# A change to a kernel

A Trainium2 kernel in Tile. Each change is traced through the code before it is run; then its result is given, and at the end why.

## The inputs

From the reference program:

~~~python
kernel_name = 'mk_gnn_ffn_d4_gnn_r16_cf23c2'
~~~

The reference program's inputs, by name, type and shape:

~~~text
x: float32 [625, 512]
src: int32 [10000]
dst: int32 [10000]
edge_weight: float32 [10000]
L0_gnn_W: float32 [512, 512]
L0_gnn_b: float32 [512]
L0_ffn_ln1_g: float32 [512]
L0_ffn_ln1_b: float32 [512]
L0_ffn_Wq: float32 [512, 512]
L0_ffn_bq: float32 [512]
L0_ffn_Wk: float32 [512, 512]
L0_ffn_bk: float32 [512]
L0_ffn_Wv: float32 [512, 512]
L0_ffn_bv: float32 [512]
L0_ffn_Wo: float32 [512, 512]
L0_ffn_bo: float32 [512]
L0_ffn_gate_W: float32 [512, 8]
L0_ffn_gate_b: float32 [8]
L0_ffn_W1: float32 [8, 512, 2048]
L0_ffn_b1: float32 [8, 2048]
L0_ffn_W2: float32 [8, 2048, 512]
L0_ffn_b2: float32 [8, 512]
L1_gnn_W: float32 [512, 512]
L1_gnn_b: float32 [512]
L1_ffn_ln_g: float32 [512]
L1_ffn_ln_b: float32 [512]
L1_ffn_wg_group: float32 [512, 4]
L1_ffn_wg_inner: float32 [4, 512, 8]
L1_ffn_W1: float32 [4, 8, 512, 128]
L1_ffn_b1: float32 [4, 8, 128]
L1_ffn_W2: float32 [4, 8, 128, 512]
L1_ffn_b2: float32 [4, 8, 512]
L1_ffn_gln_g: float32 [4, 512]
L1_ffn_gln_b: float32 [4, 512]
L2_gnn_gate_W: float32 [512, 4]
L2_gnn_gate_b: float32 [4]
L2_gnn_Wl: float32 [4, 2, 512, 512]
L2_gnn_bl: float32 [4, 2, 512]
L2_gnn_Wr: float32 [4, 2, 512, 512]
L2_ffn_W_ih: float32 [4, 2048, 512]
L2_ffn_W_hh: float32 [4, 2048, 512]
L2_ffn_b_ih: float32 [4, 2048]
L2_ffn_b_hh: float32 [4, 2048]
L2_ffn_W_sel: float32 [4, 1536]
L2_ffn_b_sel: float32 [4]
L3_gnn_W1: float32 [512, 1024]
L3_gnn_b1: float32 [1024]
L3_gnn_W2: float32 [1024, 512]
L3_gnn_b2: float32 [512]
L3_ffn_pos_w: float32 [512, 1, 3]
L3_ffn_pos_b: float32 [512]
L3_ffn_qkv_w: float32 [1536, 512]
L3_ffn_qkv_b: float32 [1536]
L3_ffn_wo_w: float32 [512, 512]
L3_ffn_wo_b: float32 [512]
~~~

## The kernel

This version passes the check below. Parts that the changes do not touch are left out, as marked.

~~~python
from contextlib import ExitStack
import concourse.bass as bass
import concourse.tile as tile
from concourse import mybir
from concourse.bass import ds
from concourse._compat import with_exitstack
F32 = mybir.dt.float32
F16 = mybir.dt.float16
BF16 = mybir.dt.bfloat16
I32 = mybir.dt.int32
U32 = mybir.dt.uint32
U16 = mybir.dt.uint16
AF = mybir.ActivationFunctionType
ALU = mybir.AluOpType
AX = mybir.AxisListType
ET = mybir.EngineType
PSUM = bass.MemoryType.PSUM
DRAM = bass.MemoryType.DRAM
N, D, P, NT = 625, 512, 125, 5
KC = D // 128
HALVES = ((0, 313), (313, 312))
EDGES = 10000
EC = EDGES // P
CAP = 32
EPS = 1e-5
NEG = -3.0e38
FAR = -1.0e30
HEADS = 8
STEPS = 25
BLOCKS = N // STEPS
# ... lines 31 to 37 stand in the diff
        nc = tc.nc
        pool = lambda name, bufs, **k: stack.enter_context(tc.tile_pool(name=name, bufs=bufs, **k))
        self.keep = pool("keep", 1)
        self.dram = pool("scratch", 1, space=DRAM)
        self.stack = stack
        self.open_mid("right")
        part = self.keep.tile([128, 1], F32, name="part")
        nc.gpsimd.iota(part, pattern=[[0, 1]], base=0, channel_multiplier=1,
                       allow_small_or_imprecise_dtypes=True)
        self.ident = self.keep.tile([128, 128], F32, name="ident")
        nc.vector.tensor_scalar(self.ident, self.iota[:, :128], part, None, op0=ALU.is_equal)
        self.ones = self.keep.tile([128, 128], F32, name="ones")
        nc.vector.memset(self.ones, 1.0)
        nc.sync.dma_start(self.x, ins["x"].rearrange("(t p) d -> p t d", p=P))
        self.graph = {
            k: self.dram.tile([P, NT, N], F32, name=f"graph_{k}") for k in ("weighted", "mean", "sym")
        }
    def open_mid(self, side):
        self.outer, self.inner = (self.stack.enter_context(ExitStack()) for _ in range(2))
        pool = lambda of, name, bufs: of.enter_context(self.tc.tile_pool(name=name + side, bufs=bufs, side=side))
        self.weights = pool(self.outer, "weights", 3)
        self.small = pool(self.outer, "small", 2)
        mid = pool(self.inner, "mid", 1)
        self.iota = mid.tile([128, N], F32, name="iota")
# ... lines 62 to 64 left out
    def weight(self, src, a, behind=None):
# ... lines 66 to 69 left out
        self.nc.sync.dma_start(v, src)
        return v
    def row_bcast(self, pool, src, n, name, bufs=None):
        t = pool.tile([128, n], F32, name=name, **({"bufs": bufs} if bufs else {}))
        self.nc.scalar.dma_start(t, bass.AP(tensor=src.tensor, offset=src.offset, ap=[[0, 128], [1, n]]))
        return t
    def columns(self, pool, ps, src, n, name):
        rows = self.small.tile([128, 128], F32, name="rows")
        self.nc.scalar.dma_start(rows[:n], src)
        return self.flip(pool, ps, rows, n, name)
    def flip(self, pool, ps, rows, n, name):
        pt = ps.tile([128, 512], F32, name="pt")
        self.nc.tensor.transpose(pt[:, :n], rows[:n], self.ident[:n, :n])
        t = pool.tile([128, n], F32, name=name)
        self.nc.vector.tensor_copy(t, pt[:, :n])
        return t
    def rsqrt(self, out, v, shape):
# ... lines 87 to 92 left out
        nc.vector.tensor_scalar(s, s, -0.5, 1.5, op0=ALU.mult, op1=ALU.add)
        nc.vector.tensor_mul(out, out, s)
    def layernorm(self, dst, src, g=None, b=None, st=None):
        nc = self.nc
        mv = self.small.tile([P, NT, 2], F32, name="ln_mv")
        if st is None:
            st = self.small.tile([P, NT, 6], F32, name="ln_st")
            for t in range(NT):
                nc.vector.bn_stats(st[:, t], src[:, t])
# ... lines 102 to 107 left out
        for t in range(NT):
            if g is None:
                nc.vector.tensor_scalar(dst[:, t], src[:, t], mv[:, t, 0:1], r[:, t:t + 1],
                                        op0=ALU.subtract, op1=ALU.mult)
            else:
                nc.vector.scalar_tensor_tensor(dst[:, t], src[:, t], mv[:, t, 0:1], g[:P], op0=ALU.subtract, op1=ALU.mult)
                nc.vector.scalar_tensor_tensor(dst[:, t], dst[:, t], r[:, t:t + 1], b[:P], op0=ALU.mult, op1=ALU.add)
    def feature_major(self, ps, dst, src):
        nc = self.nc
        for t in range(NT):
            pt = ps.tile([128, 512], F32, name="pt")
            for k in range(KC):
                nc.tensor.transpose(pt[:, k * P:(k + 1) * P], src[:, t, k * 128:(k + 1) * 128],
                                    self.ident[:P, :P])
            self.copy(t, dst[:, :, t * P:(t + 1) * P], pt[:, :KC * P].rearrange("p (k n) -> p k n", k=KC))
    def copy(self, turn, dst, src):
        if turn % 2:
            self.nc.scalar.copy(dst, src)
        else:
            self.nc.vector.tensor_copy(dst, src)
    def top8(self, values, n, pool):
        nc = self.nc
        mx = pool.tile([P, n, 8], F32, name="top_v")
        at = pool.tile([P, n, 8], U32, name="top_i")
        for i in range(n):
            nc.vector.max(mx[:, i], values[:, i])
            nc.vector.max_index(at[:, i], mx[:, i], values[:, i])
        atf = pool.tile([P, n, 8], F32, name="top_f")
        nc.vector.tensor_copy(atf, at)
        return mx, atf
    def one_hot(self, out, atf, i, weight, n):
# ... lines 139 to 141 left out
        nc.vector.tensor_tensor(out, out, weight.to_broadcast([P, n, 8]), ALU.mult)
# ... lines 143 to 150 left out
    def aggregate_T(self, ps, dst, m, h):
        for f in range(KC):
            for i, (n0, w) in enumerate(HALVES):
# ... lines 154 to 157 left out
                self.copy(i, dst[:, f, n0:n0 + w], pa[:, :w])
    def linear(self, out, xT, t, w, start=True, stop=True):
        k_n = w.shape[1]
        for k in range(k_n):
            self.nc.tensor.matmul(out, xT[:, k, t * P:(t + 1) * P], w[:, k, :],
                                  start=start and k == 0, stop=stop and k == k_n - 1)
    def linear_T(self, out, xT, n0, w, wt, c, start=True, stop=True):
        k_n = wt.shape[1]
        for k in range(k_n):
            self.nc.tensor.matmul(out, wt[:, k, c * 128:(c + 1) * 128], xT[:, k, n0:n0 + w],
                                  start=start and k == 0, stop=stop and k == k_n - 1)
    def attention(self, qT, kT, v, wo, scale, topk, finish):
# ... lines 170 to 172 left out
        with ExitStack() as st:
            E = st.enter_context
            work = E(tc.tile_pool(name="att", bufs=2))
# ... lines 176 to 187 left out
            def softmax(i):
# ... lines 189 to 205 left out
                if topk:
# ... lines 207 to 211 left out
                    for x in range(2):
                        nc.vector.scalar_tensor_tensor(p[:, x], rest[:, x], NEG, p[:, x], op0=ALU.is_equal,
                                                       op1=ALU.mult, accum_out=tot[:, x:x + 1])
                nc.vector.reciprocal(rt, tot)
                for x in range(2):
                    if topk or x:
                        nc.scalar.activation(p[:, x], p[:, x], AF.Copy, scale=rt[:, x:x + 1])
                    else:
                        nc.vector.tensor_scalar(p[:, x], p[:, x], rt[:, x:x + 1], None, op0=ALU.mult)
                state[i] = p
                yield
            def transposes(i, x):
# ... lines 224 to 226 left out
                pt = ps.tile([P, 512], F32, name="ptr")
                for k in range(NT):
                    nc.tensor.transpose(pt[:, k * P:(k + 1) * P] if k < 4 else rest_o[:P, x * 128:x * 128 + P],
                                        p[:, x, k * P:(k + 1) * P], self.ident[:P, :P])
                nc.scalar.copy(pT[:, x, :4], pt[:, :4 * P].rearrange("p (k n) -> p k n", k=4))
                if x:
                    dst, src = pT[:, :, 4], rest_o[:P, :256].rearrange("p (x n) -> p x n", x=2)[:, :, :P]
                    if topk:
                        nc.scalar.copy(dst, src)
                    else:
                        nc.vector.tensor_copy(dst, src)
            def pv(i):
                t, c = turns[i]
                _, pT = state.pop(i)
# ... lines 241 to 248 left out
                if topk:
                    nc.scalar.copy(oT[:, c], o)
# ... lines 251 to 281 left out
def graph_and_L0_gnn(C):
    nc, tc, I = C.nc, C.tc, C.ins
    W0, W1 = 512, N - 512
    with ExitStack() as st:
        E = st.enter_context
        pool = E(tc.tile_pool(name="g", bufs=1))
        T = lambda shape, name, dtype=F32: pool.tile(shape, dtype, name=name)
        ints = T([P, 2, EC], "edge_i", I32)
        nc.sync.dma_start(ints[:, 0], I["src"].rearrange("(p c) -> p c", p=P))
# ... lines 291 to 299 left out
        for k in range(2, NT):
            nc.vector.scalar_tensor_tensor(tile_of, ef[:, 0], float(P * k), tile_of, op0=ALU.is_ge, op1=ALU.add)
        nc.vector.scalar_tensor_tensor(place, tile_of, -float(P), ef[:, 0], op0=ALU.mult, op1=ALU.add)
        key = T([P, 3, EC], "key")
        above = T([P, 2, EC], "above")
        for i, bits in enumerate((17, 16)):
            nc.vector.tensor_scalar(above[:, i], C.iota[:P, :EC], 1.0, float(1 << bits), op0=ALU.add, op1=ALU.mult)
        nc.vector.scalar_tensor_tensor(key[:, 0], place, 1024.0, ef[:, 1], op0=ALU.mult, op1=ALU.add)
        nc.vector.tensor_add(key[:, 0], key[:, 0], above[:, 0])
        for i in range(2):
            nc.vector.tensor_tensor(key[:, 1 + i], ew.bitcast(U16)[:, i::2], above[:, 1], ALU.add)
# ... lines 311 to 319 left out
        def sort(t):
            left = [T([P, EC], f"left{t}{j}") for j in range(3)]
            rounds = CAP // 8
            def begin():
                for j in range(3):
                    nc.vector.scalar_tensor_tensor(left[j], tile_of, float(t), key[:, j], op0=ALU.is_equal, op1=ALU.mult)
# ... lines 326 to 330 left out
            def decode():
                nc.vector.scalar_tensor_tensor(late, left[0], 0.5, late, op0=ALU.is_ge, op1=ALU.add)
# ... lines 333 to 336 left out
                nc.vector.tensor_scalar(none[:, t], slots[:, t, 0], 1.0, -2000.0, op0=ALU.is_lt, op1=ALU.mult)
# ... lines 338 to 398 left out
        with tc.If(number > 0):
            with ExitStack() as st2:
# ... lines 401 to 404 left out
                nc.vector.scalar_tensor_tensor(source, ef[:, 0], 1.0, late, op0=ALU.add, op1=ALU.mult)
# ... lines 406 to 433 left out
        xT = T([128, KC, N], "xT")
# ... lines 435 to 438 left out
        def targets(n0, w_):
            pr = ps.tile([128, 512], F32, name="pt")
            for s in range(NT):
                nc.tensor.matmul(pr[:P, :w_], C.ones[:P, :P], count[:, s, n0:n0 + w_],
                                 start=s == 0, stop=s == NT - 1)
            nc.scalar.copy(drow[:, n0:n0 + w_], pr[:P, :w_])
# ... lines 445 to 450 left out
        def symmetric(m, t, sq, col, row):
            nc.vector.scalar_tensor_tensor(m[:, t], count[:, t], col[:, t:t + 1], row, op0=ALU.mult, op1=ALU.mult)
            diag = m[:, t, t * P:(t + 1) * P]
            nc.vector.scalar_tensor_tensor(diag, C.ident[:P, :P], sq[:, t:t + 1], diag, op0=ALU.mult, op1=ALU.add)
        ssq, tsq = T([P, NT], "ssq"), T([P, NT], "tsq")
        def source_row(t):
# ... lines 457 to 459 left out
            nc.vector.tensor_scalar(dg, C.ident[:P, :P], scol[:, t:t + 1], None, op0=ALU.mult)
            pr = ps.tile([128, 512], F32, name="pt")
            nc.tensor.matmul(pr[:P, :P], C.ones[:P, :P], dg, start=True, stop=True)
            nc.scalar.copy(srow[:, t * P:(t + 1) * P], pr[:P, :P])
# ... lines 464 to 466 left out
        def target_col():
            for t in range(NT):
                junk = C.small.tile([P, P], F32, name="junk")
                nc.vector.scalar_tensor_tensor(junk, C.ident[:P, :P], 1.0, trow[:, t * P:(t + 1) * P],
                                               op0=ALU.mult, op1=ALU.mult, accum_out=tcol[:, t:t + 1])
            nc.vector.tensor_mul(tsq, tcol, tcol)
        def turn(t):
            pt = ps.tile([128, 512], F32, name="pt")
            for k in range(KC):
                nc.tensor.transpose(pt[:, k * P:(k + 1) * P], xn[:, t, k * 128:(k + 1) * 128], C.ident[:P, :P])
            nc.scalar.copy(xT[:, :, t * P:(t + 1) * P], pt[:, :KC * P].rearrange("p (k n) -> p k n", k=KC))
        def hidden(t):
            ph = ps.tile([128, 512], F32, name="pt")
            C.linear(ph[:P], xT, t, w)
            nc.vector.tensor_add(h[:, t], ph[:P], bias[:P])
        C.stats = C.small.tile([P, NT, 6], F32, name="ln_st")
        def layer(t):
            po = ps.tile([128, 512], F32, name="pt")
            C.aggregate(po[:P], m0, t, h)
            nc.vector.scalar_tensor_tensor(C.x[:, t], po[:P], 0.0, C.x[:, t], op0=ALU.max, op1=ALU.add)
# ... lines 487 to 510 left out
def L0_ffn(C):
    nc, tc, I = C.nc, C.tc, C.ins
    E8, FF = 8, 2048
    W = lambda name: I["L0_ffn_" + name]
    with ExitStack() as st:
# ... lines 516 to 520 left out
        loaded = {}
        def load(upto):
            for key in parts[len(loaded):upto]:
                e, q, n = key
                src = W(n)[e, :, q * 512:(q + 1) * 512] if n == "W1" else W(n)[e, q * 512:(q + 1) * 512, :]
                w = ring.tile([128, KC, 512], F32, name="ring")
                nc.sync.dma_start(w, src.rearrange("(k p) n -> p k n", p=128))
                loaded[key] = w
        load(RING)
        C.layernorm(xn, C.x, st=C.stats)
        t_tok = pool.tile([P, NT, D], F32, name="t_tok")
        with ExitStack() as st2:
            apool = st2.enter_context(tc.tile_pool(name="aa", bufs=1))
# ... lines 534 to 536 left out
            with tc.tile_pool(name="a_ps", bufs=2, space=PSUM) as ps:
                xT = apool.tile([128, KC, N], F32, name="xT")
                C.feature_major(ps, xT, xn)
# ... lines 540 to 542 left out
                for dst, w, b in ((qT, "Wq", "bq"), (kT, "Wk", "bk")):
                    wt = C.weight(W(w).rearrange("(k p) n -> p k n", p=128), KC)
                    col = C.columns(pool, ps, W(b).rearrange("(c p) -> c p", p=128), KC, "col_" + b)
                    for c in range(KC):
                        for n0, n in HALVES:
                            pq = ps.tile([128, 512], F32, name="pq")
                            C.linear_T(pq[:, :n], xT, n0, n, wt, c)
# ... lines 550 to 553 left out
                for t in range(NT):
                    pv = ps.tile([P, D], F32, name="pv")
                    C.linear(pv, xT, t, wt)
# ... lines 557 to 569 left out
        sel = pool.tile([P, NT, E8], F32, name="sel")
        late = pool.tile([P, NT], F32, name="late")
        most = pool.tile([1, 1], I32, name="most")
        with ExitStack() as st2:
# ... lines 574 to 589 left out
            with tc.tile_pool(name="a_ps3", bufs=2, space=PSUM) as ps:
# ... lines 591 to 595 left out
                for t in range(NT):
                    C.linear(pg[:, t], tT, t, gw)
                pr = pool.tile([P, NT, E8], F32, name="probs")
                nc.vector.tensor_tensor(pr, pg, gb[:P, None, :].to_broadcast([P, NT, E8]), ALU.add)
                mx = pool.tile([P, NT], F32, name="gmax")
                nc.vector.reduce_max(mx, pr, axis=AX.X)
                nc.vector.tensor_tensor(pr, pr, mx[:, :, None].to_broadcast([P, NT, E8]), ALU.subtract)
                nc.scalar.activation(pr, pr, AF.Exp)
                nc.vector.reduce_sum(mx, pr, axis=AX.X)
                nc.vector.reciprocal(mx, mx)
                nc.vector.tensor_tensor(pr, pr, mx[:, :, None].to_broadcast([P, NT, E8]), ALU.mult)
                tv, tf = C.top8(pr, NT, pool)
# ... lines 608 to 620 left out
                nc.vector.scalar_tensor_tensor(slot, tf[:, :, 0], float(SLOTS), rk, op0=ALU.mult, op1=ALU.add)
                nc.vector.scalar_tensor_tensor(slot, late, float(2 * E8 * SLOTS), slot, op0=ALU.mult, op1=ALU.add)
                top = pool.tile([1, 1], F32, name="top")
                nc.vector.tensor_add(base[0:1, 0], base[0:1, NT - 1], pn[0:1, 1, NT - 1])
                nc.vector.reduce_max(top, base[0:1, 0], axis=AX.X)
                nc.vector.tensor_copy(most, top)
                nc.vector.tensor_mul(mx, gv, late)
                nc.vector.tensor_tensor(sel, oh, mx[:, :, None].to_broadcast([P, NT, E8]), ALU.mult)
                for t in range(NT):
                    nc.vector.tensor_scalar(G[:, t], slots, slot[:, t:t + 1], None, op0=ALU.is_equal)
                for h in range(E8 * SLOTS // 512):
                    for k in range(KC):
                        pt = ps.tile([128, 512], F32, name="pt")
                        for t in range(NT):
                            nc.tensor.matmul(pt, t_tok[:, t, k * 128:(k + 1) * 128], G[:, t, h * 512:(h + 1) * 512],
                                             start=t == 0, stop=t == NT - 1)
                        C.copy(k, xg[:, k, h * 512:(h + 1) * 512], pt)
                for t in range(NT):
                    dg = C.small.tile([P, P], F32, name="junk")
                    nc.vector.tensor_scalar(dg, C.ident[:P, :P], slot[:, t:t + 1], None, op0=ALU.mult)
                    pt = ps.tile([128, 512], F32, name="pt")
                    nc.tensor.matmul(pt[:, :P], C.ones[:P], dg, start=True, stop=True)
                    nc.vector.tensor_copy(srow[:, t * P:(t + 1) * P], pt[:, :P])
                b1 = C.columns(pool, ps, W("b1").rearrange("e (c p) -> (e c) p", p=128), 128, "b1")
            work = E2(tc.tile_pool(name="a_work", bufs=2))
# ... lines 646 to 650 left out
            def first(e, q):
                load(parts.index((e, q, "W1")) + 1 + RING)
                w1 = loaded[e, q, "W1"]
# ... lines 654 to 663 left out
            def second(e, q):
                load(parts.index((e, q, "W2")) + 1 + RING)
                hid, w2 = state[e, q], loaded[e, q, "W2"]
# ... lines 667 to 691 left out
            for t in range(NT):
                nc.vector.scalar_tensor_tensor(C.x[:, t], acc[t], gv[:, t:t + 1], C.x[:, t], op0=ALU.mult, op1=ALU.add)
        count = nc.values_load(most, min_val=0, max_val=N, skip_runtime_bounds_check_because="a number of nodes")
        with tc.If(count > SLOTS):
            L0_late(C, pool, tT, sel)
def L0_late(C, pool, tT, sel):
    nc, tc = C.nc, C.tc
    E8 = 8
    W = lambda name: C.ins["L0_ffn_" + name]
    with ExitStack() as st:
# ... lines 702 to 704 left out
        with tc.tile_pool(name="al_ps", bufs=2, space=PSUM) as ps:
# ... lines 706 to 708 left out
            for t in range(NT):
                pt = ps.tile([128, 512], F32, name="pt")
                nc.tensor.transpose(pt[:E8, :P], sel[:, t], C.ident[:P, :P])
                nc.vector.tensor_copy(selT[:, t], pt[:E8, :P])
# ... lines 713 to 719 left out
        for e in range(E8):
# ... lines 721 to 735 left out
            for t in range(NT):
                nc.vector.scalar_tensor_tensor(out[:, t], acc[t], sel[:, t, e:e + 1], out[:, t],
                                               op0=ALU.mult, op1=ALU.add)
        for t in range(NT):
            nc.vector.tensor_add(C.x[:, t], C.x[:, t], out[:, t])
def L1_gnn(C):
    nc, tc, I = C.nc, C.tc, C.ins
    with ExitStack() as st:
# ... lines 744 to 749 left out
        xT = pool.tile([128, KC, N], F32, name="xT")
        C.feature_major(ps, xT, xn)
# ... lines 752 to 754 left out
        for t in range(NT):
            ph = ps.tile([P, D], F32, name="ph")
            C.linear(ph, xT, t, w)
            C.copy(t, h[:, t], ph)
        for t in range(NT):
# ... lines 760 to 763 left out
            nc.vector.scalar_tensor_tensor(y, y, 0.0, xn[:, t], op0=ALU.max, op1=ALU.add)
            nc.gpsimd.tensor_add(C.x[:, t], C.x[:, t], y)
def L1_ffn(C):
    nc, tc, I = C.nc, C.tc, C.ins
    G, EX, NG = 4, 8, 5
    W = lambda name: I["L1_ffn_" + name]
    with ExitStack() as st:
# ... lines 771 to 777 left out
        lg = pool.tile([P, NT, NG, EX], F32, name="lg")
        nc.vector.memset(lg, FAR)
        with tc.tile_pool(name="c_ps", bufs=2, space=PSUM) as ps:
            xT = pool.tile([128, KC, N], F32, name="xT")
            C.feature_major(ps, xT, xin)
# ... lines 783 to 788 left out
            for t in range(NT):
                pg = ps.tile([P, G], F32, name="pg")
                C.linear(pg, xT, t, wg)
                nc.vector.tensor_copy(lg[:, t, G, :G], pg)
                pi = ps.tile([P, G * EX], F32, name="pi")
                C.linear(pi, zT, t, wi.rearrange("p k g e -> p k (g e)"))
                nc.vector.tensor_copy(lg[:, t, :G].rearrange("p g e -> p (g e)"), pi)
            b1 = C.columns(pool, ps, W("b1").rearrange("g e h -> (g e) h"), G * EX, "b1")
        n = NT * NG
        tv, tf = C.top8(lg.rearrange("p t g e -> p (t g) e"), n, pool)
# ... lines 799 to 823 left out
        with tc.tile_pool(name="c_ps1", bufs=2, space=PSUM) as ps:
            for t in range(NT):
                pt = ps.tile([128, 512], F32, name="pt")
                nc.tensor.transpose(pt[:, :P], wide[:, t].rearrange("p g e -> p (g e)"), C.ident[:P, :P])
                C.copy(t, gT[:, t * P:(t + 1) * P], pt[:, :P])
# ... lines 829 to 840 left out
        def first(g, ex):
# ... lines 842 to 849 left out
            src = gates[32 * g + ex:32 * g + ex + 1, :]
            nc.sync.dma_start(iw, bass.AP(tensor=src.tensor, offset=src.offset, ap=[[0, 128], [1, N]]))
# ... lines 852 to 870 left out
        def norm(g):
# ... lines 872 to 885 left out
            for t in range(NT):
                nc.vector.scalar_tensor_tensor(moe[:, t], moe[:, t], mv[:, t, 0:1], gg[:P], op0=ALU.subtract, op1=ALU.mult)
                nc.vector.scalar_tensor_tensor(C.x[:, t], moe[:, t], r[:, t:t + 1], C.x[:, t], op0=ALU.mult, op1=ALU.add)
# ... lines 889 to 894 left out
def L2_gnn(C):
    nc, tc, I = C.nc, C.tc, C.ins
    EX = 4
    W = lambda name: I["L2_gnn_" + name]
    with ExitStack() as st:
# ... lines 900 to 904 left out
        xT = pool.tile([128, KC, N], F32, name="xT")
        aT = pool.tile([128, KC, N], F32, name="aT")
        with tc.tile_pool(name="d_ps", bufs=2, space=PSUM) as ps:
            C.feature_major(ps, xT, xn)
# ... lines 909 to 912 left out
            for t in range(NT):
                C.linear(pg[:, t], xT, t, gw)
            pr = pool.tile([P, NT, 8], F32, name="probs")
            nc.vector.memset(pr, -1.0)
            p4 = pool.tile([P, NT, EX], F32, name="p4")
            nc.vector.tensor_tensor(p4, pg, gb[:P, None, :].to_broadcast([P, NT, EX]), ALU.add)
            mx = pool.tile([P, NT], F32, name="gmax")
            nc.vector.reduce_max(mx, p4, axis=AX.X)
            nc.vector.tensor_tensor(p4, p4, mx[:, :, None].to_broadcast([P, NT, EX]), ALU.subtract)
            nc.scalar.activation(p4, p4, AF.Exp)
            nc.vector.reduce_sum(mx, p4, axis=AX.X)
            nc.vector.reciprocal(mx, mx)
            nc.vector.tensor_tensor(pr[:, :, :EX], p4, mx[:, :, None].to_broadcast([P, NT, EX]), ALU.mult)
            tv, tf = C.top8(pr, NT, pool)
# ... lines 927 to 933 left out
        work = E(tc.tile_pool(name="d_work", bufs=2))
        ps_h = E(tc.tile_pool(name="d_ps_h", bufs=3, space=PSUM))
        ps_o = E(tc.tile_pool(name="d_ps_o", bufs=4, space=PSUM))
        for e in range(EX):
            wl, wr = (C.weight(W(n)[e, 0].rearrange("(k p) n -> p k n", p=128), KC) for n in ("Wl", "Wr"))
            hT = work.tile([128, KC, N], F32, name="hT")
            for c in range(KC):
                for n0, w in HALVES:
                    ph = ps_h.tile([128, 512], F32, name="ph")
                    C.linear_T(ph[:, :w], aT, n0, w, wl, c, stop=False)
                    C.linear_T(ph[:, :w], xT, n0, w, wr, c, start=False)
                    nc.scalar.activation(hT[:, c, n0:n0 + w], ph[:, :w], AF.Relu,
# ... lines 946 to 949 left out
            for t in range(NT):
                po = ps_o.tile([P, D], F32, name="po")
                C.linear(po, hT, t, wl)
                C.copy(t, hw[:, t], po)
            for t in range(NT):
                po = ps_o.tile([P, D], F32, name="po")
                C.linear(po, hT, t, wr, stop=False)
# ... lines 957 to 961 left out
def L2_ffn(C):
    nc, tc, I = C.nc, C.tc, C.ins
    S = 4
    W = lambda name: I["L2_ffn_" + name]
    ORDER = (0, 1, 3, 2)
    gx = C.dram.tile([S, 4, 128, N * 4], F32, name="gx")
    xs = C.dram.tile([1, (N + 1) * ROW], F32, name="xs")
    with ExitStack() as st:
        E = st.enter_context
        px = E(tc.tile_pool(name="e_px", bufs=1, space=PSUM))
        kept = [px.tile([P, D], F32, name=f"x{t}") for t in range(NT - 1)]
        st1 = E(ExitStack())
        pool = st1.enter_context(tc.tile_pool(name="e", bufs=1))
        wp = [pool.tile([128, KC, 3, 4, 3, 128], BF16, name=f"wp{e}") for e in range(S)]
        def load_whh(dst, e, g, s0, n):
            q = ORDER[g]
            nc.sync.dma_start(dst, W("WhhT")[:, e, s0:s0 + n, q * D:(q + 1) * D])
        def split(raw, e, g, s0, s):
            part = lambda i: wp[e][:, s0 + s, i, :, g].rearrange("p j (u r) -> p u j r", r=32)
            left = raw[:, s].rearrange("p (u j r) -> p u j r", u=4, j=4)
            if g == 2:
                nc.vector.tensor_scalar_mul(raw[:, s], raw[:, s], 2.0)
            nc.scalar.copy(part(0), left)
            nc.vector.tensor_tensor(left, left, part(0), ALU.subtract)
            nc.scalar.copy(part(1), left)
            nc.vector.tensor_tensor(part(2), left, part(1), ALU.subtract)
        halves = [(e, g, s0) for e in range(S) for g in range(3) for s0 in (0, 2)]
# ... lines 989 to 995 stand in the diff
                    nc.scalar.copy(kept[t], C.x[:, t])
                C.layernorm(C.x, C.x)
                C.feature_major(ps, xT, C.x)
            C.inner.close()
            st4 = E2(ExitStack())
            praw = st4.enter_context(tc.tile_pool(name="e_raw", bufs=2, side="right"))
# ... lines 1002 to 1009 stand in the diff
            b = praw.tile([64, 2, 128], F32, name="raw")
            for i, name in enumerate(("b_ih", "b_hh")):
                nc.scalar.dma_start(b[:, i], W(name))
            nc.vector.tensor_add(b[:, 0], b[:, 0], b[:, 1])
            pt = ps.tile([128, 512], F32, name="pt")
            nc.tensor.transpose(pt[:, :64], b[:, 0], C.ident[:64, :64])
            bias = p2.tile([128, 64], F32, name="bias")
            nc.vector.tensor_copy(bias, pt[:, :64])
# ... lines 1018 to 1039 stand in the diff
            ps = E2(tc.tile_pool(name="e_ps2", bufs=4, space=PSUM))
            for e in range(S):
                for g, q in enumerate(ORDER):
                    w = C.weight(W("WihT")[e, :, q * 512:(q + 1) * 512].rearrange("(k p) n -> p k n", p=128), KC)
                    turn = e * 4 + g
                    pieces = []
                    for half in halves[turn * 2:turn * 2 + 2]:
                        raw = praw.tile([128, 2, D], F32, name="raw")
                        load_whh(raw, *half, 2)
                        pieces += [(raw, *half, s) for s in range(2)]
                    for n0, n in HALVES:
                        gt = pgt.tile([128, HALVES[0][1], 4], F32, name="gt")
                        for s in range(4):
                            pg = ps.tile([128, 512], F32, name="pg")
                            for k in range(KC):
                                nc.tensor.matmul(pg[:, :n], w[:, k, s * 128:(s + 1) * 128], xT[:, k, n0:n0 + n],
                                                 start=k == 0, stop=k == KC - 1)
                            c = (e * 4 + q) * 4 + s
                            if s % 2:
                                nc.scalar.activation(gt[:, :n, s], pg[:, :n], AF.Identity, scale=2.0 if g == 2 else 1.0,
                                                     bias=(bias_2 if g == 2 else bias)[:, c:c + 1])
                            elif g == 2:
                                nc.vector.tensor_scalar(gt[:, :n, s], pg[:, :n], bias[:, c:c + 1], 2.0, op0=ALU.add, op1=ALU.mult)
                            else:
                                nc.vector.tensor_scalar(gt[:, :n, s], pg[:, :n], bias[:, c:c + 1], None, op0=ALU.add)
                            if s % 2 and pieces:
                                split(*pieces.pop(0))
# ... lines 1067 to 1069 left out
            held = E(tc.tile_pool(name="e_hist", bufs=1, side="right"))
            hist = held.tile([128, N + 1, KC], F32, name="hist")
            x4 = held.tile([P, D], F32, name="x4")
            nc.vector.tensor_copy(x4, kept[-1])
            kept[-1] = x4
        pool = st1.enter_context(tc.tile_pool(name="e2", bufs=1))
        wo = [pool.tile([128, KC, D], F32, name=f"wo{e}") for e in range(S)]
        for e in range(S):
            load_whh(wo[e], e, 3, 0, KC)
        state = st1.enter_context(tc.tile_pool(name="e_state", bufs=1))
        with tc.tile_pool(name="e_ps3", bufs=1, space=PSUM) as ps:
            recurrence(C, state, ps, wp, wo, wsel, gx, xs, hist)
        st1.close()
        C.open_mid("left")
        with tc.tile_pool(name="e_ps4", bufs=3, space=PSUM) as ps:
            for t in range(NT):
                pt = ps.tile([P, D], F32, name="pt")
                for s in range(KC):
                    nc.tensor.transpose(pt[:, s * 128:(s + 1) * 128], hist[:, 1 + t * P:1 + (t + 1) * P, s], C.ident)
                if t < NT - 1:
                    nc.scalar.copy(C.x[:, t], kept[t])
                    kept[t] = C.x[:, t]
                nc.vector.tensor_add(C.x[:, t], kept[t], pt)
def recurrence(C, pool, ps, wp, wo, wsel, gx, xs, hist):
    nc, tc = C.nc, C.tc
    S, FIRST = 4, 6
    t_ = lambda shape, name, dtype=F32: pool.tile(shape, dtype, name=name)
# ... lines 1097 to 1103 stand in the diff
    col = t_([128, 16, 3 * GAP + 1], "col")
    ga, go = t_([128, 12], "ga"), t_([128, 4], "go")
    act4, so = t_([128, 4, 4], "act4"), t_([128, 4], "so")
    c2 = act4[:, 3]
    prod = t_([128, 2, 4], "prod")
    th = t_([128, 4], "th")
    wso = t_([128, KC, 8], "wso")
    mx, ix = t_([1, 8], "mx"), t_([1, 8], "ix", U32)
    pa = ps.tile([128, 384], F32, name="pa")
    po = ps.tile([128, 128], F32, name="po")
    lg = ps.tile([1, 8], F32, name="lg")
    spare = ps.tile([128, 512], F32, name="spare")
    nc.vector.memset(left, 0.0)
# ... lines 1117 to 1124 stand in the diff
    every = range(nums[0], nums[0] + len(nums))
# ... lines 1126 to 1132 stand in the diff
                nc.sync.dma_start(xsb[b % 2], xs[0:1, b * STEPS * ROW:((b + 1) * STEPS + 1) * ROW]))
    fetch(0)
    fetch(1)
    with tc.tile_critical():
        with nc.Block() as block:
# ... lines 1138 to 1144 stand in the diff
            def _(pool):
                with pool.Fori(0, N):
                    pool.wait_ge(sem["dx"], 1)
                    pool.wait_ge(sem["pc"], 1)
                    pool.sem_clear(every)
                    pool.sem_inc(sem["cl"])
                    pool.sem_inc(sem["go"])
                    pool.sem_inc(sem["ga0"])
            @block.tensor
            def _(pe):
                name = lambda k: f"lstm_pe_{k}"
                body = lambda k: nc.body(name(k), valid_engines=[ET.PE])
                cell = pe.alloc_register("lstm_cell")
                guess = pe.alloc_register("lstm_guess")
                def logits():
                    pe.wait_ge(sem["x"], 1)
                    pe.matmul(lg, one, xrow, start=True, stop=False)
                    pe.wait_ge(sem["c"], 1)
                    for s in range(KC):
                        pe.matmul(lg, c2[:, s:s + 1], wsel[:, 1, s], start=False, stop=False)
                    pe.wait_ge(sem["ws"], 1)
                    pe.wait_ge(sem["th"], 1)
                    for s in range(KC):
                        m = pe.matmul(lg, th[:, s:s + 1], wso[:, s], start=False, stop=s == KC - 1)
                    m.then_inc(sem["lg"])
                def turn(e, parts):
                    for k in parts:
                        s, i = divmod(k, 3)
# ... lines 1173 to 1177 left out
                def tree(reg, k, to):
                    pe.br_lt(reg, 2, on_true=name(k + "01"), on_false=name(k + "23"))
                    with body(k + "01"):
                        pe.br_lt(reg, 1, on_true=name(to(0)), on_false=name(to(1)))
                    yield
                    with body(k + "23"):
                        pe.br_lt(reg, 3, on_true=name(to(2)), on_false=name(to(3)))
                    yield
                def guessed(e):
                    with body(f"guess{e}"):
                        logits()
                        pe.wait_ge(sem["hb"], 1)
                        turn(e, range(FIRST))
                        pe.wait_ge(sem["ix"], 1)
                        pe.reg_load(cell, ix[0:1, 0:1]).then_inc(sem["pc"])
# ... lines 1193 to 1197 left out
                        for s in range(KC):
                            for j in range(4):
                                m = pe.matmul(po[32 * j:32 * j + 1].rearrange("p (u r) -> p u r", r=32), left[:, s, 0:1],
                                              wo[e][:, s].rearrange("p (u j r) -> p j u r", u=4, j=4)[:, j],
                                              start=s == 0, stop=s == KC - 1)
                        m.then_inc(sem["o"])
                        pe.br(name("next"))
                def missed(e):
                    with body(f"again{e}"):
                        turn(e, range(FIRST))
                        pe.br(name(f"rest{e}"))
                with pe.Fori(0, N):
                    pe.matmul(spare[:, :256], C.ident, wo[0][:, 0, :256], start=True, stop=True)
                    pe.wait_ge(sem["g"], 1)
                    pe.reg_load(guess, gi[0:1, 0:1])
                    for half in enumerate(tree(guess, "guess", lambda e: f"guess{e}")):
                        for e in (2 * half[0], 2 * half[0] + 1):
                            guessed(e)
                    with body("missed"):
                        again = tree(cell, "again", lambda e: f"again{e}")
                        next(again)
                    for e in (0, 1):
                        missed(e)
                    next(again)
# ... lines 1222 to 1232 stand in the diff
                    act.activation(so, go, AF.Sigmoid).then_inc(sem["so"])
                    act.wait_ge(sem["c"], 1)
                    act.activation(th, c2, AF.Tanh, scale=0.5).then_inc(sem["th"])
            @block.vector
            def _(dve):
                wait = lambda k, n=1: dve.wait_ge(sem[k], n)
                def index():
                    wait("lg")
# ... lines 1241 to 1251 stand in the diff
                dve.memset(hT, 0.0).then_inc(sem["hb"])
                index()
                for b in range(BLOCKS):
                    if b >= 2:
                        dve.wait_ge(loaded[b % 2], 32 * (b // 2))
                    gxs = gxb[b % 2].rearrange("p (e g) u c -> p e g u c", e=S)
                    with dve.Fori(0, STEPS) as u:
                        wait("ix").then_inc(sem["dx"])
                        cell = nc.values_load(ix[0:1, 0:1], engines=(ET.DVE,), min_val=0, max_val=S - 1,
                                              skip_runtime_bounds_check_because="the argmax of four")
# ... lines 1262 to 1270 stand in the diff
                        dve.reduce_sum(ga, col[:, :12, ::GAP], axis=AX.X).then_inc(sem["ga"])
                        wait("o")
                        dve.transpose(col[:, 12:, :32], po.rearrange("p (s r) -> p s r", r=32)).then_inc(sem["to"])
                        wait("ifg")
                        dve.scalar_tensor_tensor(prod, act4[:, 0:2], 1.0, act4[:, 2:4], op0=ALU.add, op1=ALU.mult
                                                 ).then_inc(sem["pr"])
                        wait("to")
                        dve.tensor_tensor(go, col[:, 12:, 0], col[:, 12:, 3 * GAP], ALU.add).then_inc(sem["ao"])
                        wait("pr")
                        dve.scalar_tensor_tensor(c2, prod[:, 1], 0.5, prod[:, 0], op0=ALU.mult, op1=ALU.add
                                                 ).then_inc(sem["c"])
                        wait("so")
                        dve.tensor_tensor(wso, wsel[:, 0], so[:, :, None].to_broadcast([128, KC, 8]), ALU.mult
                                          ).then_inc(sem["ws"])
                        wait("th")
                        dve.tensor_tensor(hT, th, so, ALU.mult).then_inc(sem["h"])
                        wait("h")
                        dve.tensor_tensor(r1, hT, upper[:, :, 0], ALU.subtract).then_inc(sem["r"])
                        wait("r")
# ... lines 1290 to 1299 stand in the diff
    W = lambda name: I["L3_gnn_" + name]
    K2 = 8
    with ExitStack() as st:
        E = st.enter_context
        pool = E(tc.tile_pool(name="f", bufs=1))
        ps = E(tc.tile_pool(name="f_ps", bufs=2, space=PSUM))
        m = C.load_graph(pool, "sym")
        xn = pool.tile([P, NT, D], F32, name="xn")
        C.layernorm(xn, C.x)
        part = lambda n, j: (W(n)[:, j * 512:(j + 1) * 512] if n == "W1" else W(n)[j * 512:(j + 1) * 512, :]
                             ).rearrange("(k p) n -> p k n", p=128)
        w1 = [C.weight(part("W1", j), KC, xn[0:1, NT - 1, 0:1]) for j in range(2)]
        w2 = [C.weight(part("W2", 0), KC, xn[0:1, NT - 1, 0:1])]
        aT = pool.tile([128, KC, N], F32, name="aT")
        C.aggregate_T(ps, aT, m, xn)
        b1 = C.columns(pool, ps, W("b1").rearrange("(c p) -> c p", p=128), K2, "b1")
        b2 = C.row_bcast(pool, W("b2"), D, "b2")
        hT = pool.tile([128, K2, N], F32, name="hT")
        for j in range(2):
            for c in range(4):
                for n0, w in HALVES:
                    ph = ps.tile([128, 512], F32, name="pa")
                    C.linear_T(ph[:, :w], aT, n0, w, w1[j], c)
                    nc.scalar.activation(hT[:, j * 4 + c, n0:n0 + w], ph[:, :w], AF.Relu,
                                         bias=b1[:, j * 4 + c:j * 4 + c + 1])
        w2.append(C.weight(part("W2", 1), KC))
        hw = pool.tile([P, NT, D], F32, name="hw")
        for t in range(NT):
            po = ps.tile([P, D], F32, name="po")
            C.linear(po, hT[:, 0:4], t, w2[0], stop=False)
            C.linear(po, hT[:, 4:8], t, w2[1], start=False)
            C.copy(t, hw[:, t], po)
        for t in range(NT):
# ... lines 1333 to 1336 left out
            nc.vector.scalar_tensor_tensor(C.x[:, t], y, 0.0, C.x[:, t], op0=ALU.max, op1=ALU.add)
def L3_ffn(C):
    nc, tc, I = C.nc, C.tc, C.ins
    W = lambda name: I["L3_ffn_" + name]
    with ExitStack() as st:
# ... lines 1342 to 1346 left out
        with tc.tile_pool(name="h_ps", bufs=2, space=PSUM) as ps:
# ... lines 1348 to 1352 left out
            xT = pool.tile([128, KC, N], F32, name="xT")
            C.feature_major(ps, xT, xn)
# ... lines 1355 to 1359 left out
            for k in range(KC):
                y, x = yT[:, k], xT[:, k]
                nc.vector.tensor_scalar(y, x, pw[:, k, 1:2], pb[:, k:k + 1], op0=ALU.mult, op1=ALU.add)
                nc.vector.scalar_tensor_tensor(y[:, 1:], x[:, :N - 1], pw[:, k, 0:1], y[:, 1:],
                                               op0=ALU.mult, op1=ALU.add)
                nc.vector.scalar_tensor_tensor(y[:, :N - 1], x[:, 1:], pw[:, k, 2:3], y[:, :N - 1],
                                               op0=ALU.mult, op1=ALU.add)
# ... lines 1367 to 1377 left out
            for t in range(NT):
                pv = ps.tile([P, D], F32, name="pv")
                C.linear(pv, yT, t, w)
# ... lines 1381 to 1391 left out
def kernel_body(ctx: ExitStack, tc: tile.TileContext, ins, out: bass.AP):
    C = Ctx(tc, ins, out, ctx)
# ... lines 1394 to 1428 left out
~~~

## The check

Each version is built for the chip and then run in the instruction-level simulator with its race detector on. The run must end, and the outputs must be finite and agree with the reference within bounds. A version can fail by a data race, a semaphore race, a deadlock, NaN or inf, wrong values, a read of memory that it has not written, or a refusal by the build. The simulator fills memory that was never written with NaN and refuses most reads of bytes that still belong to an earlier tile. Tile gives a tile its slot at its first write; tiles of one tag take their slots in the order in which the code first writes them, while other ready work may be reordered; a deadlock over slots is found when the kernel is built.

## Change 1, to the kernel above

~~~diff
--- before.py
+++ after.py
@@ -31,7 +31,8 @@
 SLOTS = 128
 RING = 5
 GAP = 11
-ROW = 12
+ROW = 8
+KEPT = 0.4
 class Ctx:
     def __init__(self, tc, ins, out, stack):
         self.tc, self.nc, self.ins, self.out = tc, tc.nc, ins, out
@@ -989,7 +990,9 @@
         with ExitStack() as st2:
             E2 = st2.enter_context
             p2 = E2(tc.tile_pool(name="e_in", bufs=1))
-            xT = p2.tile([128, KC, N], F32, name="xT")
+            x_1 = p2.tile([128, KC, N + 1], F32, name="xT")
+            nc.vector.memset(x_1[:, :, 0:1], 0.0)
+            xT = x_1[:, :, 1:]
             kept.append(p2.tile([P, D], F32, name="x4"))
             with tc.tile_pool(name="e_ps", bufs=2, space=PSUM) as ps:
                 for t in range(NT):
@@ -1002,8 +1005,10 @@
             pgt = E2(tc.tile_pool(name="e_gt", bufs=2))
             st3 = E2(ExitStack())
             ps = st3.enter_context(tc.tile_pool(name="e_ps1", bufs=2, space=PSUM))
-            wx = pool.tile([128, KC, 8], F32, name="wx")
+            wx = p2.tile([128, KC, 8], F32, name="wx")
             nc.scalar.dma_start(wx, W("WselT")[:, 8:12])
+            wx_1 = p2.tile([128, KC, 8], F32, name="wx_1")
+            nc.vector.tensor_scalar_mul(wx_1, wx, -KEPT)
             wsel = pool.tile([128, 2, 4, 8], F32, name="wsel")
             nc.scalar.dma_start(wsel.rearrange("p a s e -> p (a s) e"), W("WselT")[:, 0:8])
             nc.vector.tensor_scalar_mul(wsel[:, 1], wsel[:, 1], 0.5)
@@ -1018,22 +1023,18 @@
             bias_2 = p2.tile([128, 64], F32, name="bias_2")
             nc.vector.tensor_scalar_mul(bias_2, bias, 2.0)
             sel = p2.tile([P, NT, ROW], F32, name="sel")
-            nc.vector.memset(sel, 0.0)
-            top, at = p2.tile([P, NT, 8], F32, name="top"), p2.tile([P, NT, 8], U32, name="at")
-            bsel = p2.tile([128, 8], F32, name="bsel")
-            nc.vector.memset(bsel, FAR)
+            bsel = p2.tile([128, 2, S], F32, name="bsel")
             src = W("b_sel")
-            nc.scalar.dma_start(bsel[:, :S], bass.AP(tensor=src.tensor, offset=src.offset, ap=[[0, 128], [1, S]]))
+            nc.scalar.dma_start(bsel[:, 0], bass.AP(tensor=src.tensor, offset=src.offset, ap=[[0, 128], [1, S]]))
+            nc.vector.tensor_scalar_mul(bsel[:, 1], bsel[:, 0], 1.0 - KEPT)
             for t in range(NT):
                 pt = ps.tile([128, 512], F32, name="pt")
-                C.linear(pt[:P, :8], xT, t, wx)
-                nc.vector.tensor_add(sel[:, t, :8], pt[:P, :8], bsel[:P])
+                C.linear(pt[:P, :S], xT, t, wx[:, :, :S])
+                C.linear(pt[:P, S:2 * S], xT, t, wx[:, :, :S], stop=False)
+                C.linear(pt[:P, S:2 * S], x_1, t, wx_1[:, :, :S], start=False)
+                nc.vector.tensor_add(sel[:, t], pt[:P, :ROW], bsel[:P].rearrange("p a e -> p (a e)"))
             nc.vector.memset(sel[0:1, 0, 0:1], 0.0)
-            nc.vector.memset(sel[0:1, 0, 1:8], FAR)
-            for t in range(NT):
-                nc.vector.max(top[:, t], sel[:, t, :8])
-                nc.vector.max_index(at[:, t], top[:, t], sel[:, t, :8])
-            nc.vector.tensor_copy(sel[:, :, 8], at[:, :, 0])
+            nc.vector.memset(sel[0:1, 0, 1:S], FAR)
             nc.scalar.dma_start(xs[0, :N * ROW].rearrange("(t p e) -> p t e", p=P, e=ROW), sel)
             nc.scalar.dma_start(xs[:, N * ROW:], sel[0:1, 0])
             st3.close()
@@ -1097,7 +1098,7 @@
     gxb = [t_([128, S * 4, STEPS, 4], f"gxb{i}") for i in range(2)]
     xsb = [t_([1, (STEPS + 1) * ROW], f"xsb{i}") for i in range(2)]
     xrow = t_([1, 8], "xrow")
-    gi = t_([1, 1], "gi", U32)
+    gl, gm, gi = t_([1, 8], "gl"), t_([1, 8], "gm"), t_([1, 8], "gi", U32)
     left = t_([128, KC, 2 * GAP + 1], "left")
     hT, r1, r2 = (left[:, :, k * GAP] for k in range(3))
     upper = left.bitcast(BF16)[:, :, 1::2]
@@ -1117,8 +1118,10 @@
     nc.vector.memset(act4, 0.0)
     nc.vector.memset(pa, 0.0)
     nc.vector.memset(po, 0.0)
+    nc.vector.memset(xrow, FAR)
+    nc.vector.memset(gl, FAR)
     one = C.ones[0:1, 0:1]
-    names = "g x lg mx ix dx pc gs a ta ga ifg o to ao pr c so ws th h r hb".split()
+    names = "gl gm g x lg mx ix dx pc gs a ta ga ifg o to ao pr c so ws th h r hb".split()
     sem = {k: nc.alloc_semaphore(f"lstm_{k}") for k in names}
     nums = [getattr(v, "num", v) for v in sem.values()]
     assert nums == list(range(nums[0], nums[0] + len(nums))), nums
@@ -1126,7 +1129,7 @@
     for k in ("cl", "go", "ga0"):
         sem[k] = nc.alloc_semaphore(f"lstm_{k}")
     loaded = [nc.alloc_semaphore(f"lstm_dma{i}") for i in range(2)]
-    free = [nc.alloc_semaphore(f"lstm_free{i}") for i in range(2)]
+    free = [[nc.alloc_semaphore(f"lstm_free_{k}{i}") for k in ("dve", "act")] for i in range(2)]
     def fetch(b):
         return (nc.sync.dma_start(gxb[b % 2].rearrange("p a u c -> p a (u c)"),
                                   gx[:, :, :, b * STEPS * 4:(b + 1) * STEPS * 4].rearrange("s q p f -> p (s q) f")),
@@ -1138,7 +1141,8 @@
             @block.sync
             def _(sync):
                 for b in range(2, BLOCKS):
-                    sync.wait_ge(free[b % 2], b // 2)
+                    for f in free[b % 2]:
+                        sync.wait_ge(f, b // 2)
                     for d in fetch(b):
                         d.then_inc(loaded[b % 2], 16)
             @block.gpsimd
@@ -1222,11 +1226,19 @@
                     for e in (2, 3):
                         missed(e)
                     nc.switch_bb(name("next"))
+                pe.wait_ge(sem["g"], 1)
                 logits()
             @block.scalar
             def _(act):
-                for _ in range(N):
+                for n in range(N):
+                    b, u = divmod(n, STEPS)
+                    if b >= 2 and u == 0:
+                        act.wait_ge(loaded[b % 2], 32 * (b // 2))
                     act.wait_ge(sem["ga0"], 1).then_inc(sem["ga0"], -1)
+                    act.copy(xrow[:, :S], xsb[b % 2][:, (u + 1) * ROW:(u + 1) * ROW + S]).then_inc(sem["x"])
+                    m = act.copy(hist[:, n], hT)
+                    if u == STEPS - 1 and b < BLOCKS - 2:
+                        m.then_inc(free[b % 2][1])
                     act.wait_ge(sem["ga"], 1)
                     act.activation(act4[:, 0:3].rearrange("p g s -> p (g s)"), ga, AF.Tanh, scale=0.5).then_inc(sem["ifg"])
                     act.wait_ge(sem["ao"], 1)
@@ -1241,11 +1253,8 @@
                     dve.max(mx, lg).then_inc(sem["mx"])
                     wait("mx")
                     dve.max_index(ix, mx, lg).then_inc(sem["ix"])
-                def of_inputs(b, u):
-                    row = xsb[b % 2]
-                    dve.tensor_copy(gi, row[:, ds(u * ROW + 8, 1)]).then_inc(sem["g"])
-                    dve.tensor_copy(xrow, row[:, ds(u * ROW, 8)]).then_inc(sem["x"])
-                of_inputs(0, 0)
+                dve.memset(gi.bitcast(F32), 0.0).then_inc(sem["g"])
+                dve.tensor_copy(xrow[:, :S], xsb[0][:, :S]).then_inc(sem["x"])
                 dve.memset(c2, 0.0).then_inc(sem["c"])
                 dve.memset(wso, 0.0).then_inc(sem["ws"])
                 dve.memset(th, 0.0).then_inc(sem["th"])
@@ -1262,9 +1271,13 @@
                         wait("go").then_inc(sem["go"], -1)
                         dve.tensor_copy(col[:, :, 3 * GAP], gxs[:, ds(cell, 1), :, ds(u, 1), :].rearrange("p a g u c -> p (a g) (u c)")
                                         ).then_inc(sem["gs"])
-                        of_inputs(b, u + 1)
+                        dve.scalar_tensor_tensor(gl[:, :S], lg[:, :S], KEPT, xsb[b % 2][:, ds(u * ROW + ROW + S, S)], op0=ALU.mult, op1=ALU.add
+                                                 ).then_inc(sem["gl"])
+                        wait("gl")
+                        dve.max(gm, gl).then_inc(sem["gm"])
+                        wait("gm")
+                        dve.max_index(gi, gm, gl).then_inc(sem["g"])
                         wait("gs")
-                        dve.tensor_copy(hist[:, ds(u + b * STEPS, 1)].rearrange("p a k -> p (a k)"), hT)
                         wait("a")
                         dve.transpose(col[:, :12, :32], pa.rearrange("p (b r) -> p b r", r=32)).then_inc(sem["ta"])
                         wait("ta")
@@ -1290,10 +1303,10 @@
                         dve.tensor_tensor(r2, r1, upper[:, :, GAP], ALU.subtract).then_inc(sem["hb"])
                         index()
                     if b < BLOCKS - 2:
-                        dve.drain().then_inc(free[b % 2])
+                        dve.drain().then_inc(free[b % 2][0])
                 dve.tensor_copy(hist[:, N], hT)
         nc.gpsimd.drain()
-        for k in list(sem.values()) + loaded + free:
+        for k in list(sem.values()) + loaded + free[0] + free[1]:
             nc.gpsimd.sem_clear(k)
 def L3_gnn(C):
     nc, tc, I = C.nc, C.tc, C.ins
~~~

### Trace

1. The hunks, in order.
- Constants: `ROW` 12→8, new `KEPT = 0.4`.
- `xT` becomes columns 1..625 of `x_1` [128, 4, 626], whose column 0 is zeroed.
- `wx` moves from pool "e" to `p2`; `wx_1 = -KEPT * wx` is new.
- `sel`, `bsel`: `top`, `at` and two memsets go; eight columns come from three `C.linear` calls into one `pt`.
- `gi` becomes [1, 8]; `gl`, `gm` are new.
- `xrow`, `gl` are filled with `FAR`; semaphores `gl`, `gm` are added.
- `free` becomes a DVE and an ACT semaphore per buffer; sync waits on both.
- PE waits `g` before the last `logits()`.
- ACT takes over the writes of `xrow` and `hist[:, n]`, with waits on `loaded`.
- DVE start: `of_inputs` goes, `gi` memset and a first `xrow` copy come.
- DVE loop: the guess is computed from `lg`; the hist copy goes.
- The tail drains and clears the new `free` lists.

2. Sizes in `p2`. `xT` grows by 16 bytes a partition, `wx` and `wx_1` add 128 each; `sel` falls from 240 to 160, and `top` and `at` (160 each) go. The net is a reduction. Pool "e" loses `wx`. In "e_state", two 32-byte rows come and `xsb` shrinks from 1248 to 832 bytes each (26 × 8 × 4). Space is not at risk.

3. The shifted view. `C.feature_major(ps, xT, C.x)` writes `dst[:, :, t*P:(t+1)*P]`, that is columns 1+125t to 125+125t of `x_1`. At t=4 the last is 625, the last column. Does any reader touch unwritten bytes? `C.linear(..., x_1, t, ...)` reads 125t to 125t+124: column 0 at t=0, filled by `memset(x_1[:, :, 0:1], 0.0)`, and 624 at the end. All are written. The 4-byte start offset is a multiple of the fp32 element, which is the Trainium skill's operand alignment rule (SBUF — State Buffer).

4. PSUM groups in `pt`. Group one writes columns 0:4, k=0..3, and stops. Group two writes 4:8 with `start` at k=0, `stop=False`; group three continues with `start=False`. Does the second start destroy columns 0:4? The Trainium skill (PSUM — Partial Sum Buffer) says a first matmul clears bits over the bank, not data; group one never accumulates again, so its values stay. Group three finds bits set on 4:8 by group two and adds. Both operands of each call have KC=4 slices, and the moving `wx[:, :, :S]` slice is [128, 4]. The output is [125, 4], legal.

5. `sel` contents. `tensor_add(sel[:, t], pt[:P, :ROW], ...)` writes all 8 columns for every t, so the lost memset is not missed. `bsel[:, 0]` comes from the DMA, `bsel[:, 1]` from 0.6 times it; both are written first. The second half is wx·x_n − 0.4 wx·x_{n−1} + 0.6 b, matching `KEPT*lg` plus it. Row 0 is 0, FAR, FAR, FAR in its first half; its second half is not used for n=0, where `gi` is set to 0. The dummy row N is `sel[0:1, 0]`, 8 values at `xs[:, 5000:5008]`, and `xs` has 626·8 = 5008. It fits.

6. `xrow` columns 4:8. The old row gave FAR padding through `bsel`; now `nc.vector.memset(xrow, FAR)` gives it, and both copies write only `:S`. `pe.matmul(lg, one, xrow)` reads 8 written values; `max` over `lg` still cannot pick 4..7 as long as the padding columns of `wsel` add nothing comparable to 1e30.

7. First trip. DVE sets `gi` to zero (g=1), copies `xsb[0][:, :4]` (x=1), then c, ws, th, hb. PE waits `g`, loads 0, enters `guess0`, waits `x`, `c`, `ws`, `th`, and issues `lg`. DVE's `index()` yields ix. DVE raises `dx`, PE raises `pc` with `reg_load(cell, ...)`. Pool clears all 25, then raises `cl`, `go`, `ga0`. ACT then copies row 1 into `xrow`, raising x=1; DVE computes the guess, raising gl, gm, g to 1.

8. Can ACT's write of `xrow` meet PE's read? PE's read for cell n precedes `lg`, then ix, then `pc`; `ga0` follows `pc`. Ordered, whichever branch is taken, since `pc` comes before the cell branch. PE's next read waits `x`. The initial DVE write is ordered before ACT's by the same chain. The `x` semaphore gets one increment from DVE and later ones from ACT, but each is met by PE and cleared before the next can arise.

9. `lg` now has a later reader: `scalar_tensor_tensor(gl[:, :S], lg[:, :S], KEPT, xsb...)`. Can PE overwrite the bank meanwhile? The next `logits()` follows the loop-top `pe.wait_ge(sem["g"], 1)`, and g follows gl and gm through `wait("gl")`, `wait("gm")`. After trip 624 the loop top does not run again, and the added `pe.wait_ge(sem["g"], 1)` fills that gap. The operand mix is one PSUM and one SBUF input, allowed on VectorE. `pa`, `po` and `spare` are other tiles in other banks.

10. Stale g: after trip n, could PE pass on the g of n−1? That needs PE to run past the clear; the lines that would wait on `cl` (1193–1197) are left out. `x` and `g` were cleared and raised on the same side of `go`/`ga0` in the old text, so the change does not move g relative to the clear. `gl` and `gm` are waited on only by DVE, before its next `dx`, hence before the next clear.

11. `gi` values: `gl[4:8]` stays FAR; on trip 0 `gl[1:4]` is near −4e29, above FAR, and `gl[0]` is moderate, so index 0..3 always. A wrong guess only takes the `missed` path. PE reads `gi` before its `pc`, DVE rewrites it after `go`, which follows `pc`.

12. The slice `ds(u*ROW + ROW + S, S)`: u=0 gives 12:16, u=12 gives 108:112, u=24 gives 204:208 of 208. ACT reads `(u+1)*8`, at u=24 200:204. In bounds.

13. `act.copy(hist[:, n], hT)`. Writer before: DVE's `hT` raises `h`, DVE waits `h`, later `ix`, then `dx`, then pool's `ga0`. On trip 0 the memset raises `hb`, PE waits it before `pc`. Writer after: `hT` is written after `wait("th")`, and `th` comes from an ACT instruction behind this copy; the ScalarE queue is strict FIFO by the Trainium skill (TensorE: Matmul & The Clock Gate, queue depths). FIFO issue alone is not completion, but `th` is raised only when its own ACT activation completes, and that activation is behind the [128, 4] copy in the same FIFO, so the copy is complete too. No path lets DVE write `hT` sooner. Index n matches the old `u + b*STEPS`; entry 625 remains DVE's.

14. Buffers. ACT at b=2, u=0 waits `loaded[0] >= 32`, two DMAs of 16; b=24 waits 384 = 12 × 32, and fetches 2, 4..24 give 12. Sync for b=24 needs both `free[0]` counts ≥ 12: b=0, 2..22 gives 12. ACT's free increment rides on the hist copy directly behind the last `xsb` read at u=24 in the same FIFO; the read is of 4 elements and `x` is raised by it. Could a refill land before that read? Sync also needs DVE's drain, which follows that trip's last `index()`, whose `lg` needed PE's `wait x` from exactly that ACT copy. That closes it without any FIFO claim. `loaded` cannot pass on to the next value before ACT's wait, since the refill needs ACT's `free`.

15. Removed waits: the hist copy sat after `wait("gs")`, which remains. No increment loses its waiter. The final list `loaded + free[0] + free[1]` clears all.

16. Weighing: no fault was found. The riskiest new access is the `lg` read, closed by the g waits at the loop top and before the last `logits()`; next is ACT's `hT` read, closed by `wait("th")`. The remaining doubt lies in how strictly the detector treats ACT ordering. The forecast is a pass.

Verdict before the run: it passes the check (chance of passing: 81 in 100).

### Result

The version passed the check. It also gave the right result on a Trainium2 chip.

## Why change 1 passed

A near version failed with a data race:

~~~text
PsumBankConflict: PSUM bank conflict (core 0): PE WRITE(lg_16322) and the earlier DVE READ(lg_16322) both use PSUM bank 6, partitions 0-31, and nothing orders them: the earlier instruction is DVE instruction #11581 and engine PE is only synchronized with DVE instructions through #11579.
[cut]
~~~

From that version to this one:

~~~diff
--- before.py
+++ after.py
@@ -1227,4 +1227,5 @@
                         missed(e)
                     nc.switch_bb(name("next"))
+                pe.wait_ge(sem["g"], 1)
                 logits()
             @block.scalar
~~~

The riskiest spot is the last `logits()`, outside `pe.Fori(0, N)`. The change gives `lg` a DVE reader outside `index()`, `dve.scalar_tensor_tensor(gl[:, :S], lg[:, :S], KEPT, ...)`, which runs after `ix` and `go`. It also moves `sem["x"]` from DVE to `act.copy(xrow...)`, so `wait_ge(sem["x"], 1)` no longer orders PE behind DVE's work in that trip. Inside the loop, `pe.wait_ge(sem["g"], 1)` at the top does: `g` is raised by `max_index(gi...)`, behind `wait("gl")` and `wait("gm")`, so the `lg` read has completed. After trip 624 the loop top does not run again, and the added wait does the same job.

The near version lacks only that line. Its message names PE WRITE against DVE READ of `lg`, bank 6, with PE synchronized through #11579 while the reader is #11581. The reader is likely the last trip's `scalar_tensor_tensor`; the message gives no opcode. In the kernel before the change, DVE read `lg` only in `index()`, closed by `ix`, which PE waits on.

The deciding rule stands in the message and on the Trainium skill's PSUM page: two engines on one bank and quadrant must be ordered. That page says the chip raises PSUM_COLLISION when two such accesses meet in time; the near version on a chip: not run.

The trace in hindsight. The forecast was right. Step 9 decided it: it named the new `lg` reader, the loop-top `g` wait and the gap that the wait after the loop fills. 

The numbers recount: 25 cleared semaphores, 626·8 = 5008 floats in `xs`, slice 204:208 of 208, and 384 = 12·32 at b=24.

Step 10 rested on the left-out lines around the `cl` wait, so a stale `g` was not excluded from printed code. Step 6 rested on padding columns of `wsel` whose contents are not printed. The passing run shows neither broke the check, and it settles the doubt about the detector and ACT ordering in step 16. The right result on the chip is a separate observation.

To carry over. When a PSUM tile gains a later reader, or a semaphore moves to another engine, check every later matmul into that bank, including one after the loop, for a wait that follows the reader's completion.
